# A change to a kernel

A Trainium2 kernel in Tile. Each change is traced through the code before it is run; then its result is given, and at the end why.

## The inputs

From the reference program:

~~~python
kernel_name = 'mk_seq_postln_d2_jaxref_r8_07a1cf'
~~~

The reference program's inputs, by name, type and shape:

~~~text
L0_attn_x: float32 [2, 1024, 128]
L0_attn_mask: bool [256, 256]
L0_attn_Wq: float32 [128, 128]
L0_attn_Wk: float32 [128, 128]
L0_attn_Wv: float32 [128, 128]
L0_attn_Wout: float32 [128, 128]
L0_ffn_wqkv: float32 [2, 128, 1536]
L0_ffn_q_scale: float32 [2, 64]
L0_ffn_k_scale: float32 [2, 64]
L0_ffn_wo: float32 [2, 512, 128]
L0_ffn_ln_g: float32 [2, 128]
L0_ffn_ln_b: float32 [2, 128]
L0_ffn_w1: float32 [2, 128, 682]
L0_ffn_b1: float32 [2, 682]
L0_ffn_w2: float32 [2, 341, 128]
L0_ffn_b2: float32 [2, 128]
L1_attn_Wq: float32 [2, 128, 128]
L1_attn_Wk: float32 [128, 128]
L1_attn_Wv: float32 [128, 128]
L1_attn_Wo: float32 [128, 256]
L1_ffn_gate_w: float32 [128, 8]
L1_ffn_fc_w: float32 [8, 128, 512]
L1_ffn_proj_w: float32 [8, 512, 128]
~~~

## The kernel

This version passes the check below. Parts that the changes do not touch are left out, as marked.

~~~python
from contextlib import ExitStack
import concourse.bass as bass
import concourse.tile as tile
from concourse import mybir
from concourse._compat import with_exitstack
F32 = mybir.dt.float32
AF = mybir.ActivationFunctionType
ALU = mybir.AluOpType
AX = mybir.AxisListType
P = 128
B = 2
T = 1024
D = 128
NBLK = 2
NT = 4
# ... lines 16 to 24 stand in the diff
    blocks = [(b, hf) for hf in range(NBLK) for b in range(B)]
    cp = ctx.enter_context(tc.tile_pool(name="const", bufs=1))
    xp = ctx.enter_context(tc.tile_pool(name="x", bufs=3))
    sp = ctx.enter_context(tc.tile_pool(name="small", bufs=3))
    psum = {}
    def big(name):
        return psum["b"].tile([P, 1024], F32, tag="big", name=name)
    def acc_bank(name):
        return psum["1"].tile([P, 512], F32, tag="acc", name=name)
    def one_bank(name):
        return psum["1"].tile([P, 512], F32, tag="one", name=name)
    cst = cp.tile([P, C_ALL], F32, name="cst")
    nc.sync.dma_start(cst[:, :C_BAND], a["cst"][:, :C_BAND])
    x = {}
    for b, hf in blocks:
        x[b, hf] = xp.tile([P, NT, D], F32, tag=f"x{b}{hf}", name=f"x0_{b}{hf}")
    for hf in range(NBLK):
        nc.sync.dma_start(
            x[0, hf], a["x"][0, hf * 512 : (hf + 1) * 512].rearrange("(t p) d -> p t d", p=P)
        )
    wa = cp.tile([P, 4, D], F32, name="wa")
    for n, w in enumerate(("Wq", "Wk", "Wv", "Wout")):
        nc.scalar.dma_start(wa[:, n, :], a[w])
    for hf in range(NBLK):
        nc.sync.dma_start(
            x[1, hf], a["x"][1, hf * 512 : (hf + 1) * 512].rearrange("(t p) d -> p t d", p=P)
        )
    nc.sync.dma_start(cst[:, C_BAND:], a["cst"][:, C_BAND:])
# ... lines 53 to 69 stand in the diff
        for i in range(n):
# ... lines 71 to 82 stand in the diff
            return psm.tile([P, 1024], F32, tag="mm", bufs=2, name=name)
        def exp_tile(name):
            return psm.tile([P, 512], F32, tag="ee", bufs=3, name=name)
        def acc_tile(name):
            return psm.tile([P, 512], F32, tag="aa", bufs=1, name=name)
        wpad = pool.tile([P, 2, 4, 4, 32], F32, name="wpad")
        nc.gpsimd.memset(wpad, 0.0)
        for n in range(2):
            nc.gpsimd.tensor_copy(
                wpad[:, n, :, :, 0:8].rearrange("p g h d -> p (g h) d"),
                wa[:, n, :].rearrange("p (h d) -> p h d", d=8),
            )
        nms = []
        for n in range(2):
            nm = pool.tile([P, 4, 4, 32], F32, name=f"nm{n}")
            nc.gpsimd.memset(nm, 0.0)
            nms.append(nm)
        vps = []
        for b in range(B):
            vp = pool.tile([P, 8, 16, 32], F32, name=f"vp{b}")
            nc.gpsimd.memset(vp, 1.0)
            vps.append(vp)
        xTs, zs, qks = {}, {}, {}
        def prepare_batch(b):
# ... lines 107 to 109 left out
            nc.scalar.copy(xT[:, :512], ps[:, :512])
            nc.vector.tensor_copy(xT[:, 512:], ps[:, 512:])
            xTs[b] = xT
            zs[b] = pool2.tile([P, 8, D], F32, tag="z", name=f"z{b}")
# ... lines 114 to 125 left out
        def project(u):
            b, g = divmod(u, 4)
            qT = pool2.tile([P, T], F32, tag="qT", name=f"qT{u}", bufs=3)
            kT = pool2.tile([P, T], F32, tag="kT", name=f"kT{u}", bufs=3)
            qks[u] = (qT, kT)
            for hf in range(2):
                for n, o in enumerate((qT, kT)):
                    part = o[:, hf * 512 : (hf + 1) * 512]
                    ps = exp_tile("ps_qk")
                    nc.tensor.matmul(
                        ps, wpad[:, n, g].rearrange("p h d -> p (h d)"),
                        xTs[b][:, hf * 512 : (hf + 1) * 512], start=True, stop=True,
                    )
                    if n == 0:
                        nc.scalar.activation(part, ps, AF.Copy, scale=8.0 ** -0.5)
                    else:
                        nc.scalar.activation(part, ps, AF.Identity, bias=onerow)
                    yield
        mxs = {}
        def max_matmuls(m, h):
            qT, kT = qks[m // 2]
# ... lines 147 to 150 left out
            for j in range(2):
                r = 32 * (2 * pair + j)
                nc.tensor.matmul(
                    s[:, j * 512 : (j + 1) * 512],
                    qT[r : r + 32, qt * P : (qt + 1) * P],
                    kT[r : r + 32, kh * 512 : (kh + 1) * 512],
# ... lines 157 to 168 left out
        def max_shift(m):
            qT, _ = qks[m // 2]
# ... lines 171 to 175 left out
        def exp_matmuls(m, h):
            qT, kT = qks[m // 2]
# ... lines 178 to 181 left out
            for j in range(2):
                head = 2 * (1 - pair) + j
# ... lines 184 to 196 left out
        def values_matmuls(m, kt):
# ... lines 198 to 206 left out
            if kt == 7:
                av = pool2.tile([P, 512], F32, tag="av", name="av")
                nc.scalar.copy(av, accs.pop(m))
                avs[m] = av
        avs = {}
        def values_divide(m):
            b, g = divmod(m // 2, 4)
            qh = m % 2
            av = avs.pop(m)
            ps = acc_tile("ps_av")
            transpose_tiles(ps, lambda i: av[:, i * P : (i + 1) * P], 4)
            psv = ps.rearrange("p (t h d) -> p t h d", t=4, h=4)
            rd = sp.tile([P, 4, 4], F32, tag="rd", name="rd")
            nc.vector.reciprocal(rd, psv[:, :, :, 8])
            nc.vector.tensor_mul(
# ... lines 222 to 224 left out
                psv[:, :, :, 0:8],
                rd.unsqueeze(3).to_broadcast([P, 4, 4, 8]),
            )
        def finish_batch(b):
# ... lines 229 to 231 left out
            nc.scalar.copy(zT[:, :512], ps[:, :512])
# ... lines 233 to 239 left out
            for hf in range(NBLK):
                y = xp.tile([P, NT, D], F32, tag="y", bufs=2, name=f"y{b}{hf}")
                nc.vector.scalar_tensor_tensor(
                    y.rearrange("p t d -> p (t d)"),
                    x[b, hf].rearrange("p t d -> p (t d)"), 2.0,
                    ps[:, hf * 512 : (hf + 1) * 512], ALU.mult, ALU.add,
                )
                xn = xp.tile([P, NT, D], F32, tag=f"x{b}{hf}", name=f"x1_{b}{hf}")
                layernorm(xn, y, NT)
                x[b, hf] = xn
        also = {}
        def at(step, f, *args):
            also.setdefault(step, []).append((f, args))
        UNITS, LATE = 16, 16 + AHEAD
        for m in range(UNITS):
            if m % 8 == 0 and m:
                at(16 * m - 14, prepare_batch, m // 8)
                at(16 * m - 4, prepare_values, m // 8)
            if m % 2 == 0 and m:
                parts = []
                for k in range(4):
                    at(16 * m - 10 + 2 * k, lambda parts=parts, u=m // 2: next(
                        parts[0] if parts else parts.append(project(u)) or parts[0], None))
            at(16 * m + 16, max_row, m)
            at(16 * m + 18, max_shift, m)
            for kt in range(8):
                at(LATE + 16 * m + 2 * kt + 5, values_matmuls, m, kt)
            at(LATE + 16 * m + 20, values_divide, m)
            if m % 8 == 7:
                at(LATE + 16 * m + 22, finish_batch, m // 8)
        prepare_batch(0)
        for _ in project(0):
            pass
        prepare_values(0)
        for t in range(LATE + 16 * UNITS + 24):
# ... lines 275 to 277 left out
            ss = exp_matmuls(me, he) if 0 <= me < UNITS else None
            if s is not None:
                max_reduce(m, h, s)
            if ss is not None:
                exp_apply(me, he, ss)
            for f, args in also.pop(t, ()):
                f(*args)
        assert not also
    HID = 341
    CH = [(0, 128), (128, 128), (256, 85)]
    def load_local(pool, layer):
        w = {}
        for name, shape in (
# ... lines 291 to 297 stand in the diff
            nc.sync.dma_start(w["sc"][:, 0, n, :], row.to_broadcast([P, 64]))
            nc.sync.dma_start(w["sc"][:, 1, n, 0:32], row[:, 32:64].to_broadcast([P, 32]))
            nc.sync.dma_start(w["sc"][:, 1, n, 32:64], row[:, 0:32].to_broadcast([P, 32]))
        nc.sync.dma_start(w["wo"], a["wo"][layer].rearrange("(c p) d -> p c d", p=P))
        nc.sync.dma_start(w["w1"], a["w1"][layer])
        for c, (c0, m) in enumerate(CH):
            nc.sync.dma_start(w["w2"][:m, c, :], a["w2"][layer, c0 : c0 + m, :])
            for n in range(2):
                nc.sync.dma_start(
                    w["b1"][:m, n, c : c + 1],
                    a["b1"][layer, n * HID + c0 : n * HID + c0 + m].unsqueeze(1),
                )
        nc.sync.dma_start(w["b2"], a["b2"][layer : layer + 1, :].to_broadcast([P, D]))
# ... lines 311 to 512 stand in the diff
        for b, hf in blocks:
            xb = x[b, hf]
            ps = one_bank("ps_xTc")
            transpose_tiles(ps, lambda i: xb[:, i, :], NT)
            xT = pool2.tile([P, 512], F32, tag="xTc", name="xTc")
            nc.scalar.copy(xT, ps)
            y = xp.tile([P, NT, D], F32, tag="y", bufs=2, name=f"yc{b}{hf}")
            for i in range(NT):
                t = hf * NT + i
                ps = big("ps_qkv")
                nc.tensor.matmul(
                    ps[:, :512], xT[:, i * P : (i + 1) * P], wc, start=True, stop=True
                )
                nc.scalar.copy(vs[b][:, t, :], ps[:, 384:512])
                q4 = ps[:, :384].rearrange("p (n s d) -> p n s d", n=3, s=2)
                t1 = pool2.tile([P, 3, 2, 64], F32, tag="t1c", name="t1c")
                t2 = pool2.tile([P, 3, 2, 64], F32, tag="t2c", name="t2c")
                nc.vector.tensor_mul(
                    t1.rearrange("p n s d -> p (n s) d"),
                    q4.rearrange("p n s d -> p (n s) d"),
                    cs[:, t, 0, :].unsqueeze(1).to_broadcast([P, 6, 64]),
                )
                nc.vector.tensor_mul(
                    t2.rearrange("p n s d -> p (n s) d"),
                    q4.rearrange("p n s d -> p (n s) d"),
                    cs[:, t, 1, :].unsqueeze(1).to_broadcast([P, 6, 64]),
                )
                rot = pool2.tile([P, 3, 2, 64], F32, tag="rotc", name="rotc")
                nc.gpsimd.tensor_sub(rot[:, :, 0, :], t1[:, :, 0, :], t2[:, :, 1, :])
                nc.gpsimd.tensor_add(rot[:, :, 1, :], t1[:, :, 1, :], t2[:, :, 0, :])
                ps = one_bank("ps_rotc")
                transpose_tiles(ps, lambda n: rot[:, n].rearrange("p s d -> p (s d)"), 3)
                qT = pool2.tile([P, 2, P], F32, tag="qTc", name="qTc")
                nc.scalar.activation(
                    qT.rearrange("p n q -> p (n q)"), ps[:, :256], AF.Copy, scale=float(D) ** -0.5
                )
                nc.vector.tensor_copy(kTs[b][:, t * P : (t + 1) * P], ps[:, 256:384])
                n_k = (t + 1) * P
                pc = pool2.tile([P, 2, T], F32, tag="pc", name="pc")
                sums = sp.tile([P, 2], F32, tag="sumc", name="sumc")
                nmx = sp.tile([P, 2], F32, tag="nmxc", name="nmxc")
                for n in range(2):
                    ps = big("ps_sc")
                    for k0 in range(0, n_k, 512):
                        k1 = min(k0 + 512, n_k)
                        nc.tensor.matmul(
                            ps[:, k0:k1], qT[:, n, :], kTs[b][:, k0:k1], start=True, stop=True
                        )
                    nc.vector.tensor_add(ps[:, n_k - P : n_k], ps[:, n_k - P : n_k], causal)
                    nc.vector.tensor_reduce(
                        nmx[:, n : n + 1], ps[:, :n_k], AX.X, ALU.max, negate=True
                    )
                    nc.scalar.activation(
                        pc[:, n, :n_k], ps[:, :n_k], AF.Exp,
                        bias=nmx[:, n : n + 1], accum_out=sums[:, n : n + 1],
                    )
                nc.vector.reciprocal(sums, sums)
                pT = pool2.tile([P, 8, 2, P], F32, tag="pTc", name="pTc")
                for k0 in range(0, t + 1, 4):
                    k1 = min(k0 + 4, t + 1)
                    ps = big("ps_pTc")
# ... lines 574 to 578 left out
                    copy = nc.scalar.copy if k0 else nc.vector.tensor_copy
                    copy(
                        pT[:, k0:k1].rearrange("p k n q -> p (k n q)"), ps[:, : 256 * (k1 - k0)]
                    )
                ot = acc_bank("ps_oc")
                for kt in range(t + 1):
                    nc.tensor.matmul(
                        ot[:, :256], vs[b][:, kt, :], pT[:, kt].rearrange("p n q -> p (n q)"),
                        start=(kt == 0), stop=(kt == t),
                    )
                oT = pool2.tile([P, 2, P], F32, tag="oTc", name="oTc")
                nc.scalar.copy(oT.rearrange("p n q -> p (n q)"), ot[:, :256])
                ps = one_bank("ps_woc")
                for n in range(2):
                    nc.tensor.matmul(
                        ps[:, n * P : (n + 1) * P], oT[:, n, :], woc[:, n, :],
# ... lines 595 to 605 left out
    def experts(pool2, gate, fc, proj):
        for b, hf in blocks:
            xb = x[b, hf]
# ... lines 609 to 611 left out
            nc.scalar.copy(xT, ps)
            ps = one_bank("ps_gate")
# ... lines 614 to 619 left out
            rev = revidx.unsqueeze(1).to_broadcast([P, NT, 8])
            def wide(v):
                return v.unsqueeze(2).to_broadcast([P, NT, 8])
            def tile8(tag):
                return sp.tile([P, NT, 8], F32, tag=tag, name=tag)
            def tile1(tag):
                return sp.tile([P, NT], F32, tag=tag, name=tag)
            mx = tile1("g_mx")
            nc.vector.reduce_max(mx, lg, axis=AX.X)
            ex = tile8("g_ex")
            nc.vector.tensor_sub(ex, lg, wide(mx))
            nc.scalar.activation(ex, ex, AF.Exp)
            def best(n):
                m = tile1(f"g_m{n}")
                nc.vector.reduce_max(m, ex, axis=AX.X)
# ... lines 635 to 637 left out
                at = tile1(f"g_at{n}")
                nc.vector.reduce_max(at, oh, axis=AX.X)
                nc.vector.tensor_tensor(oh, oh, wide(at), ALU.is_equal)
# ... lines 641 to 648 left out
            nc.vector.reciprocal(m1, m1)
            nc.vector.tensor_mul(won1, won1, wide(m1))
            ps = one_bank("ps_gT")
# ... lines 652 to 654 left out
            nc.scalar.copy(wT, ps[:8, :])
            oT = acc_bank("ps_moe")
            for e in range(8):
                psw = one_bank("ps_we")
                nc.tensor.matmul(
                    psw, cst[:8, C_SEL + e * P : C_SEL + (e + 1) * P], wT, start=True, stop=True
# ... lines 661 to 663 left out
                for f2 in range(2):
                    ps = big("ps_fc")
# ... lines 666 to 671 left out
                    g = pool2.tile([P, 2, 512], F32, tag="gm", name="gm", bufs=3)
                    nc.scalar.activation(g.rearrange("p f n -> p (f n)"), ps, AF.Gelu)
                    nc.vector.tensor_mul(g, g, we.unsqueeze(1).to_broadcast([P, 2, 512]))
                    for f in range(2):
                        first, last = e + f2 + f == 0, e == 7 and f2 + f == 2
                        nc.tensor.matmul(
                            oT, proj[:, e, 2 * f2 + f, :], g[:, f, :], start=first, stop=last
                        )
            oS = pool2.tile([P, 512], F32, tag="oS", name="oS")
            nc.scalar.copy(oS, oT)
            ps = one_bank("ps_om")
            transpose_tiles(ps, lambda i: oS[:, i * P : (i + 1) * P], NT)
            y = xp.tile([P, NT, D], F32, tag="y", bufs=2, name=f"ym{b}{hf}")
            nc.vector.tensor_add(y, ps.rearrange("p (t d) -> p t d", d=D), xb)
            xn = xp.tile([P, NT, D], F32, tag=f"x{b}{hf}", name=f"x4_{b}{hf}")
            layernorm(xn, y, NT)
            x[b, hf] = xn
    def store():
        for b, hf in blocks:
            nc.sync.dma_start(
# ... lines 692 to 698 stand in the diff
    nc.sync.dma_start(wc, a["wc"])
    cs = wl.tile([P, 8, 2, 64], F32, name="cs")
    nc.sync.dma_start(cs, a["cs"].rearrange("(t p) s d -> p t s d", p=P))
    woc = wl.tile([P, 2, D], F32, name="woc")
# ... lines 703 to 708 stand in the diff
        tc.tile_pool(name="psm", bufs=1, space=bass.MemoryType.PSUM) as psm,
# ... lines 710 to 719 stand in the diff
    for e in range(8):
        nc.sync.dma_start(fc[:, e, :], a["fc_w"][e])
        nc.sync.dma_start(proj[:, e], a["proj_w"][e].rearrange("(c p) d -> p c d", p=P))
    with tc.tile_pool(name="c1", bufs=1) as p1, tc.tile_pool(name="c2", bufs=2) as p2:
        second_attention(p1, p2, wc, woc, cs)
    with tc.tile_pool(name="m2", bufs=2) as p2:
        experts(p2, gate, fc, proj)
    store()
def _constants():
    import numpy as np
    f = np.float32
    cst = np.zeros((P, C_ALL), f)
    i = np.arange(P)
# ... lines 733 to 742 stand in the diff
    for e in range(8):
        cst[e, C_SEL + e * P : C_SEL + (e + 1) * P] = 1.0
    t = np.arange(T, dtype=f)
    half = np.arange(0, 64, 2, dtype=f)
    freqs = t[:, None] * (f(1.0) / f(10000.0) ** (half / f(64)))[None]
    base = (half + f(0.4 * 64)) / f(1.4 * 64)
    scale = base[None] ** ((t - f(T // 2)) / f(32))[:, None]
    cos, sin = np.cos(freqs), np.sin(freqs)
    tab = np.zeros((T, 2, 2, 64), f)
    for n, s in enumerate((scale * f(8.0), f(1.0) / scale)):
        tab[:, 0, n, :32] = tab[:, 0, n, 32:] = cos * s
        tab[:, 1, n, 32:] = sin * s
        tab[:, 1, n, :32] = -sin * s
    pos = np.arange(0, D, 2, dtype=f)
    ang = t[:, None] * (f(10000.0) ** (f(-2.0) * pos / f(D)))[None]
    cs = np.stack([np.cos(ang), np.sin(ang)], axis=1).astype(f)
    return {"cst": cst, "tab": tab, "cs": cs}
_PLAIN = {
    "x": "L0_attn_x", "Wq": "L0_attn_Wq", "Wk": "L0_attn_Wk", "Wv": "L0_attn_Wv", "Wout": "L0_attn_Wout",
    "wqkv": "L0_ffn_wqkv", "q_scale": "L0_ffn_q_scale", "k_scale": "L0_ffn_k_scale", "wo": "L0_ffn_wo",
    "ln_g": "L0_ffn_ln_g", "ln_b": "L0_ffn_ln_b", "w1": "L0_ffn_w1", "b1": "L0_ffn_b1",
    "w2": "L0_ffn_w2", "b2": "L0_ffn_b2",
    "gate_w": "L1_ffn_gate_w", "fc_w": "L1_ffn_fc_w", "proj_w": "L1_ffn_proj_w",
}
def kernel(**inputs):
    import numpy as np
    import concourse.bacc as bacc
    from concourse.bass_utils import run_bass_kernel_spmd
    data = {k: np.asarray(inputs[name]) for k, name in _PLAIN.items()}
    even_odd = np.concatenate([np.arange(0, D, 2), np.arange(1, D, 2)])
    wq, wk = np.asarray(inputs["L1_attn_Wq"]), np.asarray(inputs["L1_attn_Wk"])
    data["wc"] = np.concatenate(
        [wq[0].T[:, even_odd], wq[1].T[:, even_odd], wk.T[:, even_odd], np.asarray(inputs["L1_attn_Wv"]).T],
        axis=1,
    )
    data["woc"] = np.asarray(inputs["L1_attn_Wo"]).T
# ... lines 779 to 781 left out
    for k, v in data.items():
        v = np.ascontiguousarray(v)
        arrays[f"in_{k}"] = v
        aps[k] = nc.dram_tensor(f"in_{k}", v.shape, mybir.dt.from_np(v.dtype), kind="ExternalInput").ap()
    out = nc.dram_tensor("out", (B, T, D), F32, kind="ExternalOutput").ap()
# ... lines 787 to 790 left out
~~~

## The check

Each version is built for the chip and then run in the instruction-level simulator with its race detector on. The run must end, and the outputs must be finite and agree with the reference within bounds. A version can fail by a data race, a semaphore race, a deadlock, NaN or inf, wrong values, a read of memory that it has not written, or a refusal by the build. The simulator fills memory that was never written with NaN and refuses most reads of bytes that still belong to an earlier tile. Tile gives a tile its slot at its first write; tiles of one tag take their slots in the order in which the code first writes them, while other ready work may be reordered; a deadlock over slots is found when the kernel is built.

## Change 1, to the kernel above

~~~diff
--- before.py
+++ after.py
@@ -16,9 +16,9 @@
 EPS = 1e-5
 MASKED = -1.0e30
 C_ID, C_SH, C_CARRY, C_BAND, C_BAND0, C_CAUSAL, C_REV, C_ONE, C_SEL = (
-    0, 128, 256, 384, 576, 768, 896, 904, 905,
+    0, 128, 256, 384, 512, 640, 768, 776, 777,
 )
-C_ALL = 905 + 8 * 128
+C_ALL = 777 + 8 * 128
 @with_exitstack
 def transformer_kernel(ctx: ExitStack, tc: tile.TileContext, a, out):
     nc = tc.nc
@@ -53,17 +53,17 @@
     ident = cst[:, C_ID : C_ID + P]
     shift = cst[:, C_SH : C_SH + P]
     carry = cst[:, C_CARRY : C_CARRY + P]
-    band = cst[:, C_BAND : C_BAND + 192]
-    band0 = cst[:, C_BAND0 : C_BAND0 + 192]
+    band = cst[:, C_BAND : C_BAND + P]
+    band0 = cst[:, C_BAND0 : C_BAND0 + P]
     causal = cst[:, C_CAUSAL : C_CAUSAL + P]
     revidx = cst[:, C_REV : C_REV + 8]
     onerow = cst[:, C_ONE : C_ONE + 1]
-    eps = cp.tile([P, 1], F32, name="eps")
-    nc.vector.memset(eps, EPS)
+    neghalf = cp.tile([P, 1], F32, name="neghalf")
+    nc.vector.memset(neghalf, -0.5)
     def transpose_tiles(ps, src, n):
         for i in range(n):
             nc.tensor.transpose(ps[:, i * P : (i + 1) * P], src(i), ident)
-    def layernorm(o, y, n):
+    def norm_factors(y, n):
         st = sp.tile([P, n, 6], F32, tag="ln_st", name="ln_st")
         mv = sp.tile([P, n, 2], F32, tag="ln_mv", name="ln_mv")
         rs = sp.tile([P, n], F32, tag="ln_rs", name="ln_rs")
@@ -71,12 +71,17 @@
             nc.vector.bn_stats(st[:, i, :], y[:, i, :])
         for i in range(n):
             nc.vector.bn_aggr(mv[:, i, :], st[:, i, :])
-        nc.scalar.activation(rs, mv[:, :, 1], AF.Sqrt, bias=eps)
-        nc.vector.reciprocal(rs, rs)
+        nc.gpsimd.tensor_scalar_add(rs, mv[:, :, 1], EPS)
+        nc.gpsimd.tensor_tensor(rs, rs, neghalf.to_broadcast([P, n]), ALU.pow)
+        return mv, rs
+    def norm_apply(o, y, factors, n):
+        mv, rs = factors
         for i in range(n):
             nc.vector.tensor_scalar(
                 o[:, i, :], y[:, i, :], mv[:, i, 0:1], rs[:, i : i + 1], ALU.subtract, ALU.mult
             )
+    def layernorm(o, y, n):
+        norm_apply(o, y, norm_factors(y, n), n)
     AHEAD = 6
     def first_attention(pool, pool2, psm):
         def max_tile(name):
@@ -291,7 +296,7 @@
             ("wqkv", [P, 1536]), ("wo", [P, 4, D]), ("w1", [P, 2 * HID]), ("w2", [P, 3, D]),
             ("b1", [P, 2, 3]), ("b2", [P, D]), ("lng", [P, 1]), ("lnb", [P, 1]), ("sc", [P, 2, 2, 64]),
         ):
-            w[name] = pool.tile(shape, F32, tag=name, name=f"{name}_{layer}")
+            w[name] = pool.tile(shape, F32, tag=f"{name}{layer}", name=f"{name}_{layer}")
         nc.sync.dma_start(w["wqkv"], a["wqkv"][layer])
         for n, s in enumerate(("q_scale", "k_scale")):
             row = a[s][layer : layer + 1, :]
@@ -311,202 +316,303 @@
         nc.sync.dma_start(w["lng"], a["ln_g"][layer].unsqueeze(1))
         nc.sync.dma_start(w["lnb"], a["ln_b"][layer].unsqueeze(1))
         return w
-    def local_layers(pool, pool2, wpool, w, tab):
-        pms = []
-        for n in range(2):
-            pm = pool.tile([P, 8, 256], F32, name=f"pm{n}")
-            nc.gpsimd.memset(pm, 0.0)
-            pms.append(pm)
+    def local_layers(pool, pool2, psl, ws, tab):
+        def double(name):
+            return psl.tile([P, 1024], F32, tag="d", bufs=3, name=name)
+        def single(name):
+            return psl.tile([P, 512], F32, tag="s", bufs=2, name=name)
         x_in = dict(x)
+        tabls = []
         for layer in range(2):
-            if layer:
-                w = load_local(wpool, layer)
-            tabl = pool2.tile([P, 8, 2, 2, 64], F32, tag="tabl", name=f"tabl{layer}", bufs=1)
+            tabl = tab if layer else pool.tile([P, 8, 2, 2, 64], F32, name="tabl0")
             nc.gpsimd.tensor_mul(
                 tabl.rearrange("p t a b d -> p t (a b d)"),
                 tab.rearrange("p t a b d -> p t (a b d)"),
-                w["sc"].rearrange("p a b d -> p (a b d)").unsqueeze(1).to_broadcast([P, 8, 256]),
-            )
-            hTs, kTs, vs, x1s = {}, {}, {}, {}
-            for b, hf in blocks:
-                local_block(pool2, w, tabl, pms, b, hf, hTs, kTs, vs, x1s)
-        for b, hf in blocks:
+                ws[layer]["sc"].rearrange("p a b d -> p (a b d)").unsqueeze(1).to_broadcast([P, 8, 256]),
+            )
+            tabls.append(tabl)
+        vbufs, vhbufs = [], []
+        for n in range(5):
+            v = pool.tile([P, 8, 65], F32, name=f"vb{n}")
+            nc.gpsimd.memset(v[:, :, 64:65], 1.0)
+            vbufs.append(v)
+        for n in range(5):
+            vhbufs.append(pool.tile([P, 8, 65], F32, name=f"vh{n}"))
+        N = 32
+        tiles = [(layer, b, t) for layer in range(2) for t in range(8) for b in range(B)]
+        hTs, x1s, lasts, st = {}, {}, {}, [{} for _ in range(N)]
+        def head(layer, b, hf):
+            xb = x[b, hf]
+            hT = pool2.tile([P, 513], F32, tag="hT", name="hT", bufs=4)
+            ps = single("ps_hT")
+            transpose_tiles(ps, lambda i: xb[:, i, :], NT)
+            nc.scalar.copy(hT[0:64, 0:512], ps[0:64, :])
+            nc.vector.tensor_copy(hT[64:128, 1:513], ps[64:128, :])
+            if hf == 0:
+                nc.gpsimd.memset(hT[64:128, 0:1], 0.0)
+            else:
+                nc.gpsimd.tensor_copy(hT[64:128, 0:1], hTs[layer, b, 0][64:128, 512:513])
+            hTs[layer, b, hf] = hT
+            x1s[layer, b, hf] = xp.tile([P, NT, D], F32, tag=f"x{b}{hf}", name=f"xl_{b}{hf}")
+        ffs = {}
+        def ff_shift(layer, b, hf):
+            x1 = x1s[layer, b, hf]
+            sh = single("ps_sh")[:, :256].rearrange("p (t d) -> p t d", d=64)
+            nc.tensor.matmul(sh, shift, x1[:, :, 64:128], start=True, stop=False)
+            nc.tensor.matmul(sh[:, 1:4, :], carry, x1[:, 0:3, 64:128], start=False, stop=(hf == 0))
+            if hf:
+                nc.tensor.matmul(
+                    sh[:, 0, :], carry, lasts[layer, b], start=False, stop=True
+                )
+            else:
+                lasts[layer, b] = pool2.tile([P, 64], F32, tag="last", name="last", bufs=4)
+                nc.gpsimd.tensor_copy(lasts[layer, b], x1[:, 3, 64:128])
+            h = pool2.tile([P, NT, D], F32, tag="h", name="h")
+            nc.gpsimd.tensor_copy(h[:, :, 0:64], x1[:, :, 0:64])
+            nc.vector.tensor_copy(h[:, :, 64:128], sh)
+            ffs[layer, b, hf] = {"h": h, "ln": norm_factors(h, NT)}
+        def ff_norm(layer, b, hf):
+            f, w = ffs[layer, b, hf], ws[layer]
+            norm_apply(f["h"], f["h"], f["ln"], NT)
+            ps = single("ps_hn")
+            transpose_tiles(ps, lambda i: f["h"][:, i, :], NT)
+            hnT = pool2.tile([P, 512], F32, tag="hnT", name="hnT")
+            nc.scalar.activation(hnT, ps, AF.Identity, scale=w["lng"], bias=w["lnb"])
+            xb2 = pool2.tile([P, NT, D], F32, tag="xb2", name="xb2")
+            nc.gpsimd.tensor_add(xb2, x1s[layer, b, hf], w["b2"].unsqueeze(1).to_broadcast([P, NT, D]))
+            f["hnT"], f["xb2"], f["mts"] = hnT, xb2, []
+        def ff_in(layer, b, hf, c):
+            f, w = ffs[layer, b, hf], ws[layer]
+            c0, m = CH[c]
+            ps = double("ps_w1")
+            for n in range(2):
+                nc.tensor.matmul(
+                    ps[:m, n * 512 : (n + 1) * 512],
+                    w["w1"][:, n * HID + c0 : n * HID + c0 + m], f["hnT"], start=True, stop=True,
+                )
+            gl = pool2.tile([P, 512], F32, tag="gl", name="gl", bufs=1)
+            nc.scalar.activation(gl[:m], ps[:m, 512:], AF.Gelu, bias=w["b1"][:m, 1, c : c + 1])
+            mt = pool2.tile([P, 512], F32, tag=f"mt{c}", name=f"mt{c}", bufs=1)
+            nc.vector.scalar_tensor_tensor(
+                mt[:m], ps[:m, :512], w["b1"][:m, 0, c : c + 1], gl[:m], ALU.add, ALU.mult
+            )
+            f["mts"].append(mt)
+        def ff_out(layer, b, hf):
+            f, w = ffs.pop((layer, b, hf)), ws[layer]
+            ps = single("ps_w2")
+            for i in range(NT):
+                for c, (c0, m) in enumerate(CH):
+                    nc.tensor.matmul(
+                        ps[:, i * P : (i + 1) * P], f["mts"][c][:m, i * P : (i + 1) * P],
+                        w["w2"][:m, c, :], start=(c == 0), stop=(c == 2),
+                    )
+            x2 = xp.tile([P, NT, D], F32, tag=f"x{b}{hf}", name=f"xf_{b}{hf}")
+            nc.vector.tensor_add(x2, ps.rearrange("p (t d) -> p t d", d=D), f["xb2"])
+            x[b, hf] = x2
+        def last_norm(b, hf):
             y = xp.tile([P, NT, D], F32, tag="y", bufs=2, name=f"yl{b}{hf}")
             nc.gpsimd.tensor_add(y, x[b, hf], x_in[b, hf])
             xn = xp.tile([P, NT, D], F32, tag=f"x{b}{hf}", name=f"x2_{b}{hf}")
             layernorm(xn, y, NT)
             x[b, hf] = xn
-    def local_block(pool2, w, tabl, pms, b, hf, hTs, kTs, vs, x1s):
-        xb = x[b, hf]
-        hT = pool2.tile([P, 513], F32, tag="hT", name="hT", bufs=4)
-        ps = one_bank("ps_hT")
-        transpose_tiles(ps, lambda i: xb[:, i, :], NT)
-        nc.scalar.copy(hT[0:64, 0:512], ps[0:64, :])
-        nc.vector.tensor_copy(hT[64:128, 1:513], ps[64:128, :])
-        if hf == 0:
-            nc.gpsimd.memset(hT[64:128, 0:1], 0.0)
-        else:
-            nc.gpsimd.tensor_copy(hT[64:128, 0:1], hTs[b][64:128, 512:513])
-        hTs[b] = hT
-        ss = sp.tile([P, NT, 16], F32, tag="ss", name="ss")
-        raws = []
-        for i in range(NT):
-            hTi = hT[:, i * P : (i + 1) * P]
-            ps = big("ps_qk2")
-            for n in range(2):
-                nc.tensor.matmul(
-                    ps[:, n * 512 : (n + 1) * 512], hTi, w["wqkv"][:, n * 512 : (n + 1) * 512],
+        def project(n):
+            layer, b, t = tiles[n]
+            s, w = st[n], ws[layer]
+            s["hT"] = hTs[layer, b, t // NT][:, t % NT * P : (t % NT + 1) * P]
+            ps = double("ps_qk2")
+            for k in (1, 0):
+                nc.tensor.matmul(
+                    ps[:, k * 512 : (k + 1) * 512], s["hT"], w["wqkv"][:, k * 512 : (k + 1) * 512],
                     start=True, stop=True,
                 )
-            raw = pool2.tile([P, 1024], F32, tag="raw", name="raw", bufs=6)
-            nc.scalar.copy(raw, ps)
-            sq = pool2.tile([P, 1024], F32, tag="t2", name="sq")
-            nc.gpsimd.tensor_mul(sq, raw, raw)
-            nc.vector.reduce_sum(ss[:, i, :], sq.rearrange("p (h d) -> p h d", d=64), axis=AX.X)
-            raws.append(raw)
-        rn = sp.tile([P, NT, 16], F32, tag="rn", name="rn")
-        nc.scalar.activation(rn, ss, AF.Sqrt)
-        nc.vector.tensor_scalar_max(rn, rn, 1e-12)
-        nc.vector.reciprocal(rn, rn)
-        x1 = xp.tile([P, NT, D], F32, tag=f"x{b}{hf}", name=f"xl_{b}{hf}")
-        for i in range(NT):
-            t = hf * NT + i
-            raw = raws[i]
-            raw3 = raw.rearrange("p (h d) -> p h d", d=64)
-            nc.vector.tensor_mul(raw3, raw3, rn[:, i, :].unsqueeze(2).to_broadcast([P, 16, 64]))
-            raw4 = raw.rearrange("p (n h d) -> p n h d", n=2, d=64)
-            t2 = pool2.tile([P, 2, 8, 64], F32, tag="t2", name="t2")
+            s["raw"] = pool2.tile([P, 1024], F32, tag="raw", name="raw", bufs=2)
+            s["t1"] = pool2.tile([P, 2, 8, 64], F32, tag="t1", name="t1", bufs=3)
+            for k in (1, 0):
+                nc.scalar.copy(s["raw"][:, k * 512 : (k + 1) * 512], ps[:, k * 512 : (k + 1) * 512])
+            for k in (1, 0):
+                nc.vector.tensor_mul(
+                    s["t1"][:, k], ps[:, k * 512 : (k + 1) * 512].rearrange("p (h d) -> p h d", d=64),
+                    tabls[layer][:, t, 0, k, :].unsqueeze(1).to_broadcast([P, 8, 64]),
+                )
+            s["sq"] = pool2.tile([P, 1024], F32, tag="sq", name="sq", bufs=1)
+            nc.scalar.activation(s["sq"], s["raw"], AF.Square)
+            s["t2"] = pool2.tile([P, 2, 8, 64], F32, tag="t2", name="t2", bufs=2)
+            raw4 = s["raw"].rearrange("p (n h d) -> p n h d", n=2, d=64)
             for lo, hi in ((0, 32), (32, 0)):
                 nc.gpsimd.tensor_mul(
-                    t2[:, :, :, lo : lo + 32],
+                    s["t2"][:, :, :, lo : lo + 32],
                     raw4[:, :, :, hi : hi + 32],
-                    tabl[:, t, 1, :, lo : lo + 32].unsqueeze(2).to_broadcast([P, 2, 8, 32]),
-                )
-            t1 = pool2.tile([P, 2, 8, 64], F32, tag="t1", name="t1")
-            nc.vector.tensor_mul(
-                t1, raw4, tabl[:, t, 0, :, :].unsqueeze(2).to_broadcast([P, 2, 8, 64])
-            )
-            rot = t1.rearrange("p n h d -> p (n h d)")
-            nc.vector.tensor_add(rot, rot, t2.rearrange("p n h d -> p (n h d)"))
-            ps = big("ps_rot")
-            transpose_tiles(ps, lambda j: rot[:, j * P : (j + 1) * P], 8)
-            qT = pool2.tile([P, 4, P], F32, tag="qT2", name="qT2")
-            nc.scalar.copy(qT.rearrange("p c q -> p (c q)"), ps[:, :512])
-            kT = pool2.tile([P, 4, 192], F32, tag="kT2", name="kT2", bufs=4)
-            nc.vector.tensor_copy(
-                kT[:, :, 64:192], ps[:, 512:].rearrange("p (c k) -> p c k", c=4)
-            )
-            if t == 0:
+                    tabls[layer][:, t, 1, :, lo : lo + 32].unsqueeze(2).to_broadcast([P, 2, 8, 32]),
+                )
+        def project_v(n):
+            layer, b, t = tiles[n]
+            s = st[n]
+            ps = single("ps_v2")
+            nc.tensor.matmul(ps, s["hT"], ws[layer]["wqkv"][:, 1024:1536], start=True, stop=True)
+            s["v"], s["vh"] = vbufs[n % 5], vhbufs[n % 5]
+            s["v_ps"] = ps
+        def keep_v(n):
+            layer, b, t = tiles[n]
+            s = st[n]
+            nc.scalar.copy(s["v"][:, :, 0:64], s.pop("v_ps").rearrange("p (h d) -> p h d", d=64))
+            if t:
+                nc.sync.dma_start(s["vh"][0:64], st[n - 2]["v"][64:128])
+            else:
+                nc.gpsimd.memset(s["vh"][0:64], 0.0)
+            nc.sync.dma_start(s["vh"][64:128], s["v"][0:64])
+        def rotate(n):
+            s = st[n]
+            rn = s["rn"] = pool2.tile([P, 16], F32, tag="rn", name="rn", bufs=4)
+            nc.vector.reduce_sum(rn, s.pop("sq").rearrange("p (h d) -> p h d", d=64), axis=AX.X)
+            nc.gpsimd.tensor_scalar_max(rn, rn, 1e-24)
+            nc.gpsimd.tensor_tensor(rn, rn, neghalf.to_broadcast([P, 16]), ALU.pow)
+        def rotate_sum(n):
+            s = st[n]
+            rot = s["rot"] = s["t1"].rearrange("p n h d -> p (n h d)")
+            nc.vector.tensor_add(rot, rot, s.pop("t2").rearrange("p n h d -> p (n h d)"))
+        def scale_k(n):
+            s = st[n]
+            k = s["t1"][:, 1]
+            nc.gpsimd.tensor_mul(k, k, s["rn"][:, 8:16].unsqueeze(2).to_broadcast([P, 8, 64]))
+        def transpose_qk(n):
+            layer, b, t = tiles[n]
+            s = st[n]
+            ps = double("ps_rot")
+            transpose_tiles(ps, lambda j: s["rot"][:, j * P : (j + 1) * P], 8)
+            s["qT"] = pool2.tile([P, 4, P], F32, tag="qT2", name="qT2", bufs=1)
+            kT = s["kT"] = pool2.tile([P, 4, 192], F32, tag="kT2", name="kT2", bufs=4)
+            nc.scalar.copy(kT[:, :, 64:192], ps[:, 512:].rearrange("p (c k) -> p c k", c=4))
+            nc.scalar.copy(s["qT"].rearrange("p c q -> p (c q)"), ps[:, :512])
+            if t:
+                nc.gpsimd.tensor_copy(kT[:, :, 0:64], st[n - 2]["kT"][:, :, 128:192])
+            else:
                 nc.gpsimd.memset(kT[:, :, 0:64], 0.0)
-            else:
-                nc.gpsimd.tensor_copy(kT[:, :, 0:64], kTs[b][:, :, 128:192])
-            kTs[b] = kT
-            pm = pms[t % 2]
-            for q4 in range(2):
-                ps = big("ps_sim")
-                psv = ps.rearrange("p (n k) -> p n k", k=256)
-                for pl in range(2):
+        def scores(n):
+            layer, b, t = tiles[n]
+            s = st[n]
+            ps = double("ps_sim")
+            psv = ps.rearrange("p (r c k) -> p r c k", r=2, k=P)
+            for c in range(4):
+                for win in range(2):
                     for r in range(2):
                         nc.tensor.matmul(
-                            psv[:, r * 2 + pl, 0:192],
-                            qT[64 * r : 64 * r + 64, 2 * q4 + pl, :],
-                            kT[64 * r : 64 * r + 64, 2 * q4 + pl, :],
+                            psv[64 * win : 64 * win + 64, r, c, :],
+                            s["qT"][64 * r : 64 * r + 64, c, 64 * win : 64 * win + 64],
+                            s["kT"][64 * r : 64 * r + 64, c, 64 * win : 64 * win + P],
                             start=True, stop=True,
                         )
+            pm = s["pm"] = pool2.tile([P, 8, P], F32, tag="pm", name="pm", bufs=2)
+            for r in range(2):
                 nc.vector.tensor_add(
-                    pm[:, q4 * 4 : q4 * 4 + 4, 64:256],
-                    psv[:, :, 0:192],
-                    (band0 if t == 0 else band).unsqueeze(1).to_broadcast([P, 4, 192]),
-                )
-            nmx = sp.tile([P, 8], F32, tag="nmx", name="nmx")
-            nc.vector.tensor_reduce(nmx, pm[:, :, 64:256], AX.X, ALU.max, negate=True)
-            sums = sp.tile([P, 8], F32, tag="sums", name="sums")
-            for n in range(8):
+                    pm[:, 4 * r : 4 * r + 4, :], psv[:, r],
+                    (band0 if t == 0 else band).unsqueeze(1).to_broadcast([P, 4, P]),
+                )
+            nb = s["nb"] = pool2.tile([P, 8], F32, tag="nb", name="nb", bufs=2)
+            nc.vector.tensor_reduce(nb, pm, AX.X, ALU.max)
+            nb3 = nb.rearrange("p (r c) -> p r c", r=2)
+            nc.vector.scalar_tensor_tensor(
+                nb3, nb3, -1.0, s["rn"][:, 0:8].rearrange("p (c r) -> p r c", r=2), ALU.mult, ALU.mult
+            )
+        def exps(n):
+            s = st[n]
+            for k in range(8):
+                head = 2 * (k % 4) + k // 4
                 nc.scalar.activation(
-                    pm[:, n, 64:256], pm[:, n, 64:256], AF.Exp,
-                    bias=nmx[:, n : n + 1], accum_out=sums[:, n : n + 1],
-                )
-            nc.vector.reciprocal(sums, sums)
-            nc.gpsimd.tensor_mul(
-                pm[:, :, 64:256], pm[:, :, 64:256], sums.unsqueeze(2).to_broadcast([P, 8, 192])
-            )
-            ps = one_bank("ps_v2")
-            nc.tensor.matmul(ps, hT[:, i * P : (i + 1) * P], w["wqkv"][:, 1024:1536], start=True, stop=True)
-            v = pool2.tile([P, 512], F32, tag="v", name="v", bufs=5)
-            nc.vector.tensor_copy(v, ps)
-            vs[b, t] = v
-            pts = []
-            for own in range(2) if t else (1,):
-                ps = big("ps_pT")
-                transpose_tiles(ps, lambda n: pm[:, n, own * P : (own + 1) * P], 8)
-                pT = pool2.tile([P, 8, P], F32, tag=f"pT{own}", name=f"pT{own}")
-                pf = pT.rearrange("p n q -> p (n q)")
-                nc.scalar.copy(pf[:, :512], ps[:, :512])
-                nc.vector.tensor_copy(pf[:, 512:], ps[:, 512:])
-                pts.append((pT, vs[b, t - 1 + own]))
-            ot = acc_bank("ps_o").rearrange("p (c q) -> p c q", c=4)
-            for n in range(8):
-                q4, r, pl = n // 4, n // 2 % 2, n % 2
-                c = 2 * q4 + pl
-                head = 2 * c + r
-                for m, (pT, v) in enumerate(pts):
-                    nc.tensor.matmul(
-                        ot[64 * r : 64 * r + 64, c, :],
-                        v[:, head * 64 : (head + 1) * 64],
-                        pT[:, n, :],
-                        start=(m == 0), stop=(m == len(pts) - 1),
-                    )
-            oT = pool2.tile([P, 4, P], F32, tag="oT", name="oT")
-            nc.scalar.copy(oT, ot)
-            ps = one_bank("ps_wo")
+                    s["pm"][:, k, :], s["pm"][:, k, :], AF.Exp,
+                    scale=s["rn"][:, head : head + 1], bias=s["nb"][:, k : k + 1],
+                )
+        def transpose_p(n):
+            s = st[n]
+            ps = double("ps_pT")
+            transpose_tiles(ps, lambda k: s["pm"][:, k, :], 8)
+            pT = s["pT"] = pool2.tile([P, 8, P], F32, tag="pT", name="pT", bufs=1)
+            nc.scalar.copy(pT.rearrange("p n q -> p (n q)"), ps)
+        def outputs(n):
+            s = st[n]
+            ps = s["po"] = double("ps_o")
+            for r in range(2):
+                for c in range(4):
+                    for win in range(2):
+                        nc.tensor.matmul(
+                            ps[64 * win : 64 * win + 64, r * 512 + c * 65 : r * 512 + (c + 1) * 65],
+                            s["pT"][:, 4 * r + c, 64 * win : 64 * win + 64],
+                            s["v" if win else "vh"][:, 2 * c + r, :],
+                            start=True, stop=True,
+                        )
+        def divide(n):
+            s = st[n]
+            po = s.pop("po").rearrange("p (r x) -> p r x", r=2)[:, :, :260].rearrange(
+                "p r (c d) -> p r c d", d=65
+            )
+            rs = sp.tile([P, 2, 4], F32, tag="rs", name="rs", bufs=4)
+            nc.vector.reciprocal(rs, po[:, :, :, 64])
+            o = s["o"] = pool2.tile([P, 4, 2, 64], F32, tag="o", name="o", bufs=2)
+            nc.vector.tensor_mul(
+                o.rearrange("p c r d -> p r c d"), po[:, :, :, 0:64],
+                rs.unsqueeze(3).to_broadcast([P, 2, 4, 64]),
+            )
+        def transpose_o(n):
+            s = st[n]
+            ps = single("ps_oT")
+            transpose_tiles(ps, lambda c: s["o"][:, c].rearrange("p r d -> p (r d)"), 4)
+            oT = s["oT"] = pool2.tile([P, 4, P], F32, tag="oT", name="oT", bufs=1)
+            nc.scalar.copy(oT.rearrange("p c q -> p (c q)"), ps)
+        def add_out(n):
+            layer, b, t = tiles[n]
+            s = st[n]
+            ps = single("ps_wo")
             for c in range(4):
                 nc.tensor.matmul(
-                    ps[:, :D], oT[:, c, :], w["wo"][:, c, :], start=(c == 0), stop=(c == 3)
-                )
-            nc.vector.tensor_add(x1[:, i, :], ps[:, :D], xb[:, i, :])
-        x1s[b, hf] = x1
-        sh = one_bank("ps_sh")[:, :256].rearrange("p (t d) -> p t d", d=64)
-        nc.tensor.matmul(sh, shift, x1[:, :, 64:128], start=True, stop=False)
-        nc.tensor.matmul(sh[:, 1:4, :], carry, x1[:, 0:3, 64:128], start=False, stop=(hf == 0))
-        if hf:
-            nc.tensor.matmul(
-                sh[:, 0, :], carry, x1s[b, hf - 1][:, 3, 64:128], start=False, stop=True
-            )
-        h = pool2.tile([P, NT, D], F32, tag="h", name="h")
-        nc.gpsimd.tensor_copy(h[:, :, 0:64], x1[:, :, 0:64])
-        nc.vector.tensor_copy(h[:, :, 64:128], sh)
-        layernorm(h, h, NT)
-        ps = one_bank("ps_hn")
-        transpose_tiles(ps, lambda i: h[:, i, :], NT)
-        hnT = pool2.tile([P, 512], F32, tag="hnT", name="hnT", bufs=1)
-        nc.vector.tensor_scalar(hnT, ps, w["lng"], w["lnb"], ALU.mult, ALU.add)
-        xb2 = pool2.tile([P, NT, D], F32, tag="xb2", name="xb2", bufs=1)
-        nc.gpsimd.tensor_add(xb2, x1, w["b2"].unsqueeze(1).to_broadcast([P, NT, D]))
-        mts = []
-        for c, (c0, m) in enumerate(CH):
-            ps = big("ps_w1")
-            for n in range(2):
-                nc.tensor.matmul(
-                    ps[:m, n * 512 : (n + 1) * 512],
-                    w["w1"][:, n * HID + c0 : n * HID + c0 + m], hnT, start=True, stop=True,
-                )
-            gl = pool2.tile([P, 512], F32, tag="gl", name="gl")
-            nc.scalar.activation(gl[:m], ps[:m, 512:], AF.Gelu, bias=w["b1"][:m, 1, c : c + 1])
-            mt = pool2.tile([P, 512], F32, tag=f"mt{c}", name=f"mt{c}", bufs=1)
-            nc.vector.scalar_tensor_tensor(
-                mt[:m], ps[:m, :512], w["b1"][:m, 0, c : c + 1], gl[:m], ALU.add, ALU.mult
-            )
-            mts.append(mt)
-        ps = one_bank("ps_w2")
-        for i in range(NT):
-            for c, (c0, m) in enumerate(CH):
-                nc.tensor.matmul(
-                    ps[:, i * P : (i + 1) * P], mts[c][:m, i * P : (i + 1) * P], w["w2"][:m, c, :],
-                    start=(c == 0), stop=(c == 2),
-                )
-        x2 = xp.tile([P, NT, D], F32, tag=f"x{b}{hf}", name=f"xf_{b}{hf}")
-        nc.vector.tensor_add(x2, ps.rearrange("p (t d) -> p t d", d=D), xb2)
-        x[b, hf] = x2
+                    ps[:, :D], s["oT"][:, c, :], ws[layer]["wo"][:, c, :], start=(c == 0), stop=(c == 3)
+                )
+            s["wo_ps"] = ps
+        def add_x(n):
+            layer, b, t = tiles[n]
+            nc.vector.tensor_add(
+                x1s[layer, b, t // NT][:, t % NT, :], st[n].pop("wo_ps")[:, :D],
+                x[b, t // NT][:, t % NT, :],
+            )
+        more = {}
+        def at(step, f, *args):
+            more.setdefault(step, []).append((f, args))
+        for layer in range(2):
+            for hf in range(2):
+                for b in range(B):
+                    last = 16 * layer + 8 * hf + 6 + b
+                    at(last + 5, ff_shift, layer, b, hf)
+                    at(last + 6, ff_norm, layer, b, hf)
+                    for c in range(3):
+                        at(last + 7, ff_in, layer, b, hf, c)
+                    at(last + 8, ff_out, layer, b, hf)
+                    if layer == 0:
+                        at(last + 9, head, 1, b, hf)
+                    else:
+                        at(last + 9, last_norm, b, hf)
+        for hf in range(NBLK):
+            for b in range(B):
+                head(0, b, hf)
+        def run(f, n):
+            if 0 <= n < N:
+                f(n)
+        for step in range(N + 9):
+            run(scale_k, step - 1)
+            run(transpose_qk, step - 2)
+            run(transpose_p, step - 3)
+            run(project, step)
+            run(scores, step - 2)
+            run(transpose_o, step - 4)
+            run(outputs, step - 3)
+            run(exps, step - 2)
+            run(rotate, step)
+            run(project_v, step)
+            run(divide, step - 3)
+            run(add_out, step - 4)
+            run(rotate_sum, step)
+            run(add_x, step - 4)
+            run(keep_v, step)
+            for f, args in more.pop(step, ()):
+                f(*args)
+        assert not more
     def second_attention(pool, pool2, wc, woc, cs):
         kTs = {b: pool.tile([P, T], F32, name=f"kTc{b}") for b in range(B)}
         vs = {b: pool.tile([P, 8, D], F32, name=f"vc{b}") for b in range(B)}
@@ -692,7 +798,7 @@
                 out[b, hf * 512 : (hf + 1) * 512].rearrange("(t p) d -> p t d", p=P), x[b, hf]
             )
     wl = ctx.enter_context(tc.tile_pool(name="wl", bufs=1))
-    w0 = load_local(wl, 0)
+    ws = [load_local(wl, 0)]
     tab = wl.tile([P, 8, 2, 2, 64], F32, name="tab")
     nc.sync.dma_start(tab, a["tab"].rearrange("(t p) a b d -> p t a b d", p=P))
     wc = wl.tile([P, 512], F32, name="wc")
@@ -703,6 +809,7 @@
     nc.sync.dma_start(woc, a["woc"].rearrange("(n p) d -> p n d", p=P))
     gate = wl.tile([P, 8], F32, name="gate")
     nc.sync.dma_start(gate, a["gate_w"])
+    ws.append(load_local(wl, 1))
     ordered = {mybir.EngineType.PE, mybir.EngineType.Activation, mybir.EngineType.DVE}
     with (
         tc.tile_pool(name="a1", bufs=1) as p1, tc.tile_pool(name="a2", bufs=2) as p2,
@@ -710,10 +817,14 @@
         tc.manual_schedule(engines=ordered),
     ):
         first_attention(p1, p2, psm)
+    with (
+        tc.tile_pool(name="l1", bufs=1) as p1, tc.tile_pool(name="l2", bufs=1) as p2,
+        tc.tile_pool(name="psl", bufs=1, space=bass.MemoryType.PSUM) as psl,
+        tc.manual_schedule(engines=ordered | {mybir.EngineType.Pool}),
+    ):
+        local_layers(p1, p2, psl, ws, tab)
     psum["b"] = ctx.enter_context(tc.tile_pool(name="psb", bufs=3, space=bass.MemoryType.PSUM))
     psum["1"] = ctx.enter_context(tc.tile_pool(name="ps1", bufs=1, space=bass.MemoryType.PSUM))
-    with tc.tile_pool(name="l1", bufs=1) as p1, tc.tile_pool(name="l2", bufs=2) as p2:
-        local_layers(p1, p2, wl, w0, tab)
     we = ctx.enter_context(tc.tile_pool(name="we", bufs=1))
     fc = we.tile([P, 8, 512], F32, name="fc")
     proj = we.tile([P, 8, 4, D], F32, name="proj")
@@ -733,10 +844,12 @@
     cst[:, C_ID : C_ID + P] = np.eye(P, dtype=f)
     cst[i[:-1], C_SH + i[1:]] = 1.0
     cst[P - 1, C_CARRY] = 1.0
-    c = np.arange(192)
-    in_band = (c[None] >= i[:, None]) & (c[None] <= i[:, None] + 64)
-    cst[:, C_BAND : C_BAND + 192] = np.where(in_band, f(0), f(MASKED))
-    cst[:, C_BAND0 : C_BAND0 + 192] = np.where(in_band & (c[None] >= 64), f(0), f(MASKED))
+    c, q = np.arange(P), i % 64
+    in_band = (c[None] >= q[:, None]) & (c[None] <= q[:, None] + 64)
+    cst[:, C_BAND : C_BAND + P] = np.where(in_band, f(0), f(MASKED))
+    cst[:, C_BAND0 : C_BAND0 + P] = np.where(
+        in_band & ((c[None] >= 64) | (i[:, None] >= 64)), f(0), f(MASKED)
+    )
     cst[:, C_CAUSAL : C_CAUSAL + P] = np.where(i[None] <= i[:, None], f(0), f(MASKED))
     cst[:, C_REV : C_REV + 8] = 8 - np.arange(8)
     cst[:, C_ONE] = i % 32 == 8
~~~

### Trace

1. Hunks in order.
 - Constants: `C_BAND`/`C_BAND0` narrow from 192 to 128 columns; later offsets move.
 - Prologue: `eps` goes, `neghalf` comes; layernorm splits into `norm_factors` (Pool `pow`) and `norm_apply`.
 - `load_local`: one tag per layer.
 - `local_layers`: rewritten as a 32-tile pipeline of N + 9 steps. PSUM tags are `d` (3 × 2 banks) and `s` (2 × 1 bank). SBUF tags of pool `l2` are `raw, t1, t2, sq, rn, qT2, kT2, pm, nb, pT, o, oT, hT, last, h, hnT, xb2, gl, mt*`, with ten fixed `vb`/`vh` buffers in `l1`.
 - Tail: layer 1's weights load early; pools `l1`, `l2` both have `bufs=1`; `psl` comes in; a second manual schedule, around `local_layers`, includes Pool; `psb`/`ps1` open after it.
 - `_constants`: masks for 64-query windows.

2. Offsets: 384 + 128 = 512, 640, 768, 776, 777, total 777 + 1024 = 1801. The slices `band` and `band0` are P wide, and `_constants` fills the same names. This agrees.

3. Mask against keys. Old column c for query i was allowed in [i, i+64]. With i = 64·win + q and the key slice starting at `64 * win`, the new column lies in [q, q+64]. For t = 0 the old c ≥ 64 becomes c ≥ 64 in window 0 and always true in window 1, which is what `(i[:, None] >= 64)` says. Equal.

4. Values. Window 0 reads `vh`: rows 0:64 from `st[n - 2]["v"][64:128]`, rows 64:128 from `v[0:64]`. `kT[:, c, 0:128]` holds the previous tile's last 64 keys and then this tile's first 64. Window 1 uses `v` with `kT` 64:192. Column 64 of each `vb` is set to 1.0 and carried by both DMAs; at t = 0 rows 0:64 are zero and their probabilities are exp of about -1e30. All 65 columns are written before use.

5. Normalisation. `scale=rn[head]` and `nb = -max*rn[head]`, with head = 2(k%4) + k//4 = 2c + r. `rearrange("p (c r) -> p r c")` gives the same head. K is scaled by `rn[:, 8:16]` before its transpose. `rn` is clamped at 1e-24, so `pow` -0.5 stays finite.

6. PSUM. `psl` takes 6 + 2 = 8 banks and closes before 6 + 2 more are taken. In `scores`, row group r writes bank r only, so the two row tiles never meet in one bank, the case the Trainium skill's PSUM page forbids. In `outputs`, 4·65 = 260 columns fit in bank r. Pool touches no PSUM operand in the new code.

7. Can the PSUM slots block? Per step, tag `d` serves ps_rot, ps_pT, ps_qk2, ps_sim, ps_o, and ps_w1 where `ff_in` runs; only ps_o is held, until `divide`, with no `d` tile started between. Tag `s` holds ps_v2 (until `keep_v`) and ps_wo (until `add_x`) together, which is two of two, and no third starts between. This closes.

8. Pipeline SBUF slots at step n:
 - `t1` (3): tile n-2 is last read in `transpose_qk`, ahead of `project(n)`.
 - `rn` (4): three live.
 - `kT2` (4): read again by tile n+2, three live.
 - `pm` (2): tile n-3 is transposed before `scores` makes the new one.
 - `pT`, `qT2`, `oT`, `sq` (1): made and consumed inside one step, earlier in program order than the next write.
 - `vb`/`vh` (5): last read three steps after the write.
 All close.

9. x tags (3): x_in, xl and xf are live in layer 0. xl of layer 1 is first written at step 20, after xl of layer 0 was last read. `head(1,0,0)` runs at step 15, before `project(16)`; `head(1,1,0)` runs at 16, before `project(17)`. `hT` (4) reuses hT(0,0,0), whose last tile ran by step 7. This closes.

10. Feed-forward slots, all one deep unless given, because `l2` has `bufs=1`. For layer 0, hf 0: b=0 has last = 6, b=1 has last = 7.
 - Step 11: shift(b0).
 - Step 12: norm(b0), shift(b1).
 - Step 13: in(b0) ×3, norm(b1).
 - Step 14: out(b0), in(b1) ×3.
 - Step 15: head(1,b0), out(b1).
 The lists append in the b order, so b0's entry comes first within a step.

11. `h`: norm(b0) at 12 reads it before shift(b1) writes. `hnT`: in(b0) at 13 comes before norm(b1). `mt*`: out(b0) at 14 comes before in(b1). Those three turn over in time with one slot.

12. `xb2`: is one slot enough? It is written by `nc.gpsimd.tensor_add(xb2, x1s[layer, b, hf], ...)` in norm and read by `nc.vector.tensor_add(x2, ps..., f["xb2"])` in `ff_out`. xb2(b0) is written at step 12 and read at step 14. xb2(b1) is first written at step 13. Its tag has no `bufs` argument, so the pool's 1 holds. Pool at step 13 therefore waits for DVE's add at step 14.

13. Can DVE reach that add without Pool's later work? `local_layers` runs under `ordered | {mybir.EngineType.Pool}`, so Pool cannot pass its blocked add. At step 14, before the `more` list, DVE runs `scores(12)`: the mask add into `pm` reads ps_sim. Those matmuls read `kT[:, :, 0:64]` of tile 12, written by `nc.gpsimd.tensor_copy(kT[:, :, 0:64], st[n - 2]["kT"][:, :, 128:192])` in `transpose_qk(12)`, also at step 14 and so behind the blocked Pool add. DVE's `rotate_sum(14)` likewise needs `t2`, which Pool writes in `project(14)`.

14. The cycle is: Pool xb2(b1) at 13 → DVE `ff_out(b0)` add at 14 → DVE `pm` add at 14 → PE scores(12) → Pool kT copy at 14 → Pool xb2(b1). Every edge is a data dependency, a slot release or a fixed queue order; no timing opens it. The before-version also had one `xb2` slot, but there norm and output of one block both preceded the next block's norm.

15. Weighing: arithmetic, masks, banks and the other slots hold. The one-deep `xb2`, with lifetimes that overlap across b, closes a cycle on every schedule. It should be found when the kernel is built, before any value is computed; the forecast is a deadlock over slots.

Verdict before the run: it deadlocks (chance of passing: 4 in 100).

### Result

The version deadlocked.

~~~text
DeadlockException: Deadlock detected!
Tile xb2_5493 (needed by I-5494, InstTensorTensor from kernel.py::382) is waiting for a slot of tag 'xb2' (without tag= or offset=, a tile's tag is its name) of pool 'l2' (bufs=1); all of that tag's slots are held by xb2_5323.
If the tiles on a line above must be live at the same time, raise bufs= for their tag or give some of them another tag.
  line 900, in kernel: with tile.TileContext(nc) as tc:
~~~

## Trying a fix

Steps 12 to 14 found this fault: the waiting `xb2_5493` (I-5494, the Pool add in `ff_norm`) and the holder `xb2_5323` fit b1 and b0, one step apart. Two overlapping lives need two slots; `h` and `hnT` turn over within one.

~~~diff
--- before.py
+++ after.py
@@ -379,5 +379,5 @@
             hnT = pool2.tile([P, 512], F32, tag="hnT", name="hnT")
             nc.scalar.activation(hnT, ps, AF.Identity, scale=w["lng"], bias=w["lnb"])
-            xb2 = pool2.tile([P, NT, D], F32, tag="xb2", name="xb2")
+            xb2 = pool2.tile([P, NT, D], F32, tag="xb2", name="xb2", bufs=2)
             nc.gpsimd.tensor_add(xb2, x1s[layer, b, hf], w["b2"].unsqueeze(1).to_broadcast([P, NT, D]))
             f["hnT"], f["xb2"], f["mts"] = hnT, xb2, []
~~~

With two slots, b1's add at step 13 no longer waits for b0's read at step 14. The next `ff_norm` comes at step 20, after both reads at 14 and 15, so two suffice. The cost is 2 KiB per partition: printed tiles then come to about 198 KiB before the `small` pool, against about 208 usable. The remaining risks are the left-out `small` tags and a later fault that the deadlock hid. Chance of passing: 88 in 100.

The patched version passed the check.

The pass confirms that a second `xb2` slot removes the deadlock; the patched version was not run on a chip. The patch cures the fault and adds no order. It gives up 2048 bytes per partition of `l2` and no part of the pipeline or its overlap. The space estimate could not count left-out `small` tags, but the version built. The printed code shows no other such place to mend.

## Why change 1 failed

The rule, borne out by message and code: a slot returns only after its tile's last use, so a first write that needs that slot, on an engine kept in order, blocks that engine's later work until that use is done.

Before the change `local_block` traced one block's `x2` add ahead of the next block's `xb2`, and `local_layers` stood outside `tc.manual_schedule`. One slot was enough there.

On a chip. The build stops while the instructions are being ordered, so no program exists and nothing reaches a chip.

The trace in hindsight. Steps 10 to 14 decided it and hold: norm at 12 and 13, output at 14 and 15, one slot, and Pool kept in order. Recounting `last + 5` to `last + 9` for last = 6 and 7 gives the same steps.

The result bears out step 12. Step 14's exact chain agrees with the code but is not named in the message.

The patched version changes only the `bufs` of `xb2` and passed, so the slots that steps 7 to 9 and 11 found sufficient raise no fault in the check. No second fault showed, and the deciding steps rest on printed lines.

To carry over. When a block's stages are spread over pipeline steps, list each tag's write step and last-read step for neighbouring blocks and compare the overlap with `bufs`. Where more tiles overlap than the tag has slots and the writing engine is kept in order, check whether the releasing reader sits behind work that needs that engine.
